# A change to a kernel

A Trainium2 kernel in raw Bass. Each change is traced through the code before it is run; then its result is given, and at the end why.

## The inputs

From the reference program:

~~~python
kernel_name = 'mk_xattn_ffn_d2_seqx_r8_52f7ee'
~~~

The reference program's inputs, by name, type and shape:

~~~text
x: float32 [8, 256, 128]
ctx_1024: float32 [8, 256, 128]
mask_Bx1xSxS2_ik1: int32 [8, 1, 256, 256]
L0_xattn_Wq: float32 [128, 128]
L0_xattn_bq: float32 [128]
L0_xattn_Wk: float32 [128, 128]
L0_xattn_bk: float32 [128]
L0_xattn_Wv: float32 [128, 128]
L0_xattn_bv: float32 [128]
L0_xattn_Wo: float32 [128, 128]
L0_xattn_bo: float32 [128]
L0_ffn_w1: float32 [512, 128]
L0_ffn_conv_w: float32 [512, 1, 3]
L0_ffn_conv_b: float32 [512]
L0_ffn_w2: float32 [128, 512]
L1_xattn_Wq: float32 [128, 128]
L1_xattn_bq: float32 [128]
L1_xattn_Wk: float32 [128, 128]
L1_xattn_bk: float32 [128]
L1_xattn_Wv: float32 [128, 128]
L1_xattn_bv: float32 [128]
L1_xattn_Wo: float32 [128, 128]
L1_xattn_bo: float32 [128]
L1_ffn_router_w: float32 [8, 128]
L1_ffn_fc1_w: float32 [8, 512, 128]
L1_ffn_fc2_w: float32 [8, 128, 512]
~~~

## The kernel

This version passes the check below. Parts that the changes do not touch are left out, as marked.

~~~python
import numpy as np
import concourse.bass as bass
from concourse import mybir
from contextlib import ExitStack
# ... lines 5 to 10 stand in the diff
ACT = mybir.ActivationFunctionType
AX = mybir.AxisListType
P = 128
DMA = 16
LN_EPS = 1e-5
QUANT_EPS = 1e-5
ROUND = 1.5 * 2.0 ** 23
MASK_A, MASK_B = 625.0 * 512.0, 3125.0
assert MASK_A * MASK_B == 1e9
STEPS = {
    "pv": (5, 5),
    "router": (None, 1),
    "ctx": (1, 1),
    "max1": (0, 2),
    "qk": (3, 3),
    "v": (7, 5),
    "mask": (None, 8),
    "max0": (11, 11),
    "x": (10, 15),
    "outT": (2, 3),
    "normT": (5, 7),
    "y": (8, 8),
    "a_log": (None, 0),
    "a_ctx": (2, 1),
    "a_max1": (0, 1),
    "a_out1": (0, 0),
    "a_qk": (3, 3),
    "a_v": (8, 6),
    "a_norm": (6, 7),
    "a_out0": (9, 9),
    "a_mask": (None, 7),
    "a_max0": (11, 11),
    "a_x": (9, 15),
    "d_norm": (3, 3),
    "d_qk": (5, 4),
    "d_res": (9, 9),
    "d_ln": (11, 12),
# ... lines 48 to 50 left out
def build(nc, inp, out):
    NB, S, D = inp["mask"].shape[1], inp["mask"].shape[4], inp["x"].shape[2]
    NT = S // P
# ... lines 54 to 77 left out
    with ExitStack() as ctx:
# ... lines 79 to 91 left out
        BANKS_HEAD = (0, 2)
# ... lines 93 to 102 left out
        minus_half = sb("minus_half", [P, NB * NT])
# ... lines 104 to 157 left out
        e_base = sb("e_base", [P, E])
        r_log = [sb(f"r_log{r}", [P, NT, E]) for r in range(2)]
        r_top = sb("r_top", [P, NT, 8])
        r_idx = sb("r_idx", [P, NT, 8], U32)
        r_gap = sb("r_gap", [P, NT])
        r_pick = sb("r_pick", [P, 2, NT, E])
        r_member = [sb(f"r_member{r}", [P, NT, E], BF16) for r in range(2)]
        r_before = [sb(f"r_before{r}", [P, NT + 1, E], BF16) for r in range(2)]
        r_rank = sb("r_rank", [P, NT + 1, E])
        r_place = sb("r_place", [P, NT, E])
        r_chosen = sb("r_chosen", [P, 2, NT, E])
        r_slot = sb("r_slot", [P, 2, NT], U32)
        NR = E + TILES
        t_num = sb("t_num", [1, NR], I32)
        t_iota = sb("t_iota", [1, NR])
        t_limit = sb("t_limit", [1, 2, NTT])
        t_upto = sb("t_upto", [1, E, E])
        t_cmp = sb("t_cmp", [1, E, NTT])
        t_sums = sb("t_sums", [1, E, E])
        t_count = sb("t_count", [1, 2, E])
        t_end = sb("t_end", [1, 2, E])
        t_done = sb("t_done", [1, 3, E])
        t_move = sb("t_move", [1, E])
        t_shift = sb("t_shift", [1, E])
        t_step = sb("t_step", [1, E])
        t_first = sb("t_first", [1, LATE])
        t_past = sb("t_past", [1, LATE, E - 1])
        t_prod = sb("t_prod", [1, LATE, E - 1])
        t_red = sb("t_red", [1, 2, LATE])
        t_tab = [sb(f"t_tab{w}", [1, 2, LATE], I32) for w in range(2)]
        x_ring = sb("x_ring", [P, RING, ROW])
        m_xT = sb("m_xT", [P, 2, P])
        m_w = sb("m_w", [P, WR, EH])
        m_h = sb("m_h", [P, 2, EC, P])
        y_back = k_blocks[0][:, :, :, :].rearrange("p s j k -> p (s j k)").bitcast(F32).rearrange(
            "p (g k f) -> p g k f", g=NG, k=2)
# ... lines 194 to 199 stand in the diff
        fa_last = sb("fa_last", [P, NT])
        xn_all = probs[:, 0, :, :, :].rearrange("p j k q -> p (j k q)").rearrange("p (n d) -> p n d", d=D)
        q_dram = [nc.dram_tensor(f"q_dram{r}", (H, HR, S), F32).ap() for r in range(2)]
        k_dram = [nc.dram_tensor(f"k_dram{r}", (H, 3 * DH, S), F32).ap() for r in range(2)]
        slots_dram = nc.dram_tensor("slots_dram", (SLOTS, ROW), F32).ap()
        y_dram = nc.dram_tensor("y_dram", (2 * NTOK, D), F32).ap()
        held = sem("held")
        x_loaded = [sem(f"x_loaded{part}") for part in range(3)]
        ctx_loaded = [sem("ctx_loaded0"), sem("ctx_loaded1")]
        wqk_loaded, wvo_loaded, w1_loaded = sem("wqk_loaded"), sem("wvo_loaded"), sem("w1_loaded")
        bias_loaded, bo_loaded = sem("bias_loaded"), sem("bo_loaded")
        ffn_loaded, conv_loaded = sem("ffn_loaded"), sem("conv_loaded")
        minus_loaded = [sem("minus_loaded0"), sem("minus_loaded1")]
        experts_loaded = sem("experts_loaded")
        x_rest = sem("x_rest")
        v_ready = sem("v_ready")
        zero_stored = sem("zero_stored")
        out_stored = sem("out_stored")
        const_ready = sem("const_ready")
        cast_ready = sem("cast_ready")
        stack_zeroed = [sem("stack_zeroed0"), sem("stack_zeroed1")]
        bias_ready, bo_sum = sem("bias_ready"), sem("bo_sum")
        x_biased = sem("x_biased")
        wq_scaled = sem("wq_scaled")
        f_stat, f_tern = sem("f_stat"), sem("f_tern")
        consts = sem("consts")
        class Ln:
            def __init__(self, n):
                self.st = sem(n + "_ln_stats")
                self.rstd = sem(n + "_ln_rstd")
                self.xn = sem(n + "_ln_xn")
                if n in ("a0", "f0"):
                    self.q = sem(n + "_ln_quant")
                self.xT = sem(n + "_ln_xT")
                if n != "a1":
                    self.xs = sem(n + "_ln_xT_sb")
        class Att:
            def __init__(self, n):
                s = lambda x: sem(n + "_" + x)
                self.qk_ps, self.qk_hi, self.qk_lo = s("qk_ps"), s("qk_hi"), s("qk_lo")
                self.to_dram = s("to_dram")
                self.stack = [s("stack_half0"), s("stack_half1")]
                self.v_ps, self.v_sb = s("v_ps"), s("v_sb")
                self.s_ps, self.s_max = s("s_ps"), s("s_max")
# ... lines 244 to 258 left out
                self.r_gap, self.r_half, self.r_w = s("router_gap"), s("router_tanh"), s("router_weight")
# ... lines 260 to 263 left out
        ln_pre, ln_a0, ln_f0, ln_a1 = Ln("pre"), Ln("a0"), Ln("f0"), Ln("a1")
        att = [Att("a0"), Att("a1")]
        fa_kept = sem("fa_kept")
        h_ps, h_act = sem("h_ps"), sem("h_act")
        h_mid, h_conv = sem("h_mid"), sem("h_conv")
        g_ps, g_stat, g_round, g_int = sem("g_ps"), sem("g_stat"), sem("g_round"), sem("g_int")
# ... lines 270 to 282 left out
        def bodies(eng, body, part, between={}):
# ... lines 284 to 299 left out
        def misc_bank(l, b):
            if l == 1 and isinstance(b, int) and b < 0:
                return BANKS_HEAD[b + 2]
# ... lines 303 to 319 left out
        def pre_apply(eng, part, applied):
            for n in PRE_TILES[part]:
                last = eng.tensor_scalar(xn_all[:, n, :], x_res[:, n, :], ln_mv[:, n, 0:1], ln_rstd[:, n:n + 1],
                                         ALU.subtract, ALU.mult)
            last.then_inc(applied, 1)
        def ln_stats(eng, s, b, produced):
# ... lines 326 to 330 left out
            if s is ln_f0 and b > 0:
# ... lines 332 to 335 left out
        def ln_power(eng, s, b):
# ... lines 337 to 339 left out
            eng.tensor_tensor(ln_rstd[:, 0:NT], ln_ve[:, 0:NT], minus_half[:, 0:NT], ALU.pow).then_inc(s.rstd, 1)
        def ln_apply(eng, s, b, add_bias=None):
            eng.wait_ge(s.rstd, b * 2 + 2)
            eng.wait_ge(s.xT, b)
            for i in range(NT):
                last = eng.tensor_scalar(xn[:, i, :], x_tile(b, i), ln_mv[:, i, 0:1], ln_rstd[:, i:i + 1],
                                         ALU.subtract, ALU.mult)
# ... lines 347 to 358 left out
        def quantise_rows(eng, s, b):
            hold(eng, s.q, b * 6 + 3)
            for i in range(NT):
                last = eng.tensor_scalar(xn[:, i, :], xn[:, i, :], qa[:, i, 2:3], ROUND, ALU.mult, ALU.add)
            last.then_inc(s.q, 1)
            hold(eng, s.q, b * 6 + 4)
            eng.tensor_scalar(xn[:, :, :], xn[:, :, :], ROUND + 127.0, ROUND - 128.0, ALU.min, ALU.max).then_inc(s.q, 1)
            hold(eng, s.q, b * 6 + 5)
            for i in range(NT):
                last = eng.tensor_scalar(xn[:, i, :], xn[:, i, :], ROUND, qa[:, i, 1:2], ALU.subtract, ALU.mult)
# ... lines 369 to 376 left out
            q_src = q_dram[r].rearrange("(s j) w q -> (j w) s q", j=HPS)
            eng.dma_start(q_stack[r][:, sets, :].bitcast(F32), q_src[:, sets, :]).then_inc(a.stack[half], DMA)
            for j in range(HPS):
                k_src = k_dram[r].rearrange("(s j) w q -> j w s q", j=HPS)[j]
                eng.dma_start(k_blocks[r][j * HR + DH:(j + 1) * HR, sets, j, :].bitcast(F32),
                              k_src[:, sets, :]).then_inc(a.stack[half], DMA)
        def parts_store(eng, a, r):
            eng.dma_start(q_dram[r][:, DH:HR, :].rearrange("h w q -> h (w q)"),
                          qk_parts[:, 0:3, :].bitcast(F32).rearrange("p t q -> p (t q)")).then_inc(a.to_dram, DMA)
            eng.dma_start(k_dram[r][:, :, :].rearrange("h w q -> h (w q)"),
                          qk_parts[:, 3:6, :].bitcast(F32).rearrange("p t q -> p (t q)")).then_inc(a.to_dram, DMA)
        def max_loads(eng, a, b, r, half):
            eng.wait_ge(a.mT_sb, b * 2 + half + 1)
            for part in range(2):
                eng.dma_start(q_stack[r][part:part + (HPS - 1) * HR + 1:HR, 2 * half:2 * half + 2, :].bitcast(F32),
                              maxT[part * HPS:(part + 1) * HPS, half, :, :]).then_inc(a.m_in[half], DMA)
        def mask_load(eng, a, b):
            eng.dma_start(mask_in[:, :, :, :], inp["mask"][:, b, :, :, :]).then_inc(a.k_in, DMA)
        def minus_load(eng, r):
            for j in range(HPS):
                rows_j = slice(j * HR, j * HR + 2)
                eng.dma_start(k_blocks[r][rows_j, :, j, :].bitcast(F32),
                              minus[rows_j, None, :].to_broadcast([2, SETS, S])).then_inc(minus_loaded[r], DMA)
        def in_packs(s):
            return len([j for j in range(TILES) if j // PACK % PACKS == s])
        def pack_landed(j):
            g = j // PACK
            return landed[g % PACKS], (g // PACKS * PACK + min(PACK, TILES - g * PACK)) * DMA
        def table_values(eng, part, row):
            n = (EARLY, LATE)[part]
            top = ((E - 1) * EW, SLOTS - P)[row]
            _, values = nc.values_load_multi_w_load_instructions(
                t_tab[part][0:1, row, 0:n], engines=[eng.engine], min_val=0, max_val=top,
                skip_runtime_bounds_check_because="sums of counts that add up to two for each token")
            return values
        def attention_sync(eng, l, part, between={}):
# ... lines 413 to 419 stand in the diff
                elif l == 1 and two_ahead(l, b) and after(b, -1):
                    eng.wait_ge(a.k_q, b + 2)
                    eng.wait_ge(a.k_k, b + 2)
                    mask_load(eng, a, b + 2)
                if exists(b + 1) and (l == 1 or after(b, -1)):
                    if exists(b - 1):
                        eng.wait_ge(a.t_ps, b * 16)
                    stack_loads(eng, a, b + 1, 1 - r, 1)
                if exists(b):
                    max_loads(eng, a, b, r, 1)
                if two_ahead(l, b):
                    eng.wait_ge(a.qk_lo, b + 3)
                    if after(b, -1):
                        for half in range(2):
                            eng.wait_ge(a.stack[half], (b + 1) * 5 * DMA)
                    else:
                        for half in range(2):
                            eng.wait_ge(att[0].stack[half], NB * 5 * DMA)
                    parts_store(eng, a, r)
                    hold(eng, a.to_dram, (b + 3) * 2 * DMA)
                    if exists(b):
                        eng.wait_ge(a.t_ps, b * 16 + 8)
                    else:
                        eng.wait_ge(att[0].t_ps, NB * 16)
                    stack_loads(eng, a, b + 2, r, 0)
                if exists(b + 1):
                    max_loads(eng, a, b + 1, 1 - r, 0)
            bodies(eng, body, part, between)
        @block.sync
        def _(eng):
            def x_load(part):
                t = slice(part * NT, (part + 1) * NT if part < 2 else NB * NT)
                eng.dma_start(x_res[:, t, :], inp["x"][:, t, :]).then_inc(x_loaded[part], DMA)
            a = att[0]
            x_load(0)
            eng.dma_start(b_all[:, :], inp["b"]).then_inc(bias_loaded, DMA)
            x_load(1)
            eng.wait_ge(const_ready, 2)
            for r in range(2):
                eng.dma_start(q_dram[r][:, 0:DH, :], zeros[:, :]).then_inc(zero_stored, DMA)
            x_load(2)
            eng.dma_start(w_all[:, 2:4, :], inp["w"][:, 2:4, :]).then_inc(wvo_loaded, DMA)
            eng.wait_ge(const_ready, 3)
            eng.wait_ge(stack_zeroed[0], 2)
            minus_load(eng, 0)
            eng.dma_start(w_all[:, 4:8, :], inp["w"][:, 4:8, :]).then_inc(w1_loaded, DMA)
            eng.dma_start(bo_all[:, :, :].rearrange("p l d -> p (l d)"),
                          inp["bo"].partition_broadcast(P)).then_inc(bo_loaded, DMA)
            eng.dma_start(ffn_w[:, :, :], inp["ffn_w"]).then_inc(ffn_loaded, DMA)
            eng.wait_ge(a.qk_lo, 1)
            parts_store(eng, a, 0)
            eng.wait_ge(zero_stored, 2 * DMA)
            hold(eng, a.to_dram, 2 * DMA)
            for half in range(2):
                stack_loads(eng, a, 0, 0, half)
            eng.wait_ge(stack_zeroed[1], 2)
            minus_load(eng, 1)
            eng.wait_ge(a.qk_lo, 2)
            parts_store(eng, a, 1)
            eng.dma_start(ctxT[:, 2:NB, :], inp["ctxT"][:, 2:NB, :]).then_inc(ctx_loaded[1], DMA)
            hold(eng, a.to_dram, 4 * DMA)
            eng.wait_ge(a.stack[0], 5 * DMA)
            stack_loads(eng, a, 1, 1, 0)
            eng.dma_start(conv[:, :, :], inp["conv"]).then_inc(conv_loaded, DMA)
            eng.dma_start(conv_rows[:, :, :].rearrange("p k h -> p (k h)"),
# ... lines 485 to 490 stand in the diff
                              [P, SLOTS // P // RING, RING * ROW])).then_inc(zero_stored, DMA)
            eng.dma_start(experts[:, :], inp["experts"].rearrange("p e w f -> p (e w f)")).then_inc(experts_loaded, DMA)
            attention_sync(eng, 1, "head")
            attention_sync(eng, 1, "main 1")
            def rows_load(j, first):
                g = j // PACK
                if g >= PACKS and j % PACK == 0:
                    eng.wait_ge(y_out[g % PACKS], g // PACKS * PACK * DMA)
                eng.dma_start(x_ring[:, j % RING, :], slots_dram[bass.ds(first, P), :]).then_inc(landed[g % PACKS], DMA)
            a = att[1]
            eng.wait_ge(t_ready, 1)
            firsts = table_values(eng, 0, 1)
            eng.wait_ge(a.scattered, EARLY_B * 2 * NT * DMA)
            for j in range(EARLY):
                rows_load(j, firsts[j])
            eng.wait_ge(t_ready, 2)
            firsts = table_values(eng, 1, 1)
            eng.wait_ge(a.scattered, NB * 2 * NT * DMA)
            for j in range(EARLY, TILES):
                rows_load(j, firsts[j - EARLY])
            for s in range(PACKS):
                eng.wait_ge(y_out[s], in_packs(s) * DMA)
            y_src = y_dram.rearrange("(k p n) d -> p k (n d)", k=2, p=P)
            for g in range(NG):
                eng.dma_start(y_back[:, g, :, :], y_src[:, :, g * GT * D:(g + 1) * GT * D]).then_inc(landed[g], DMA)
            for g in range(NG):
                eng.wait_ge(y_added, 2 * g + 2)
                eng.dma_start(out[:, g * GT:(g + 1) * GT, :], x_res[:, g * GT:(g + 1) * GT, :]).then_inc(out_stored, DMA)
            eng.wait_ge(out_stored, NG * DMA)
        def route_members(eng, t, r):
            a = att[1]
            eng.wait_ge(a.r_top, 3 * t + 3)
            eng.tensor_tensor(r_gap[:, :], r_top[:, :, 0], r_top[:, :, 1], ALU.subtract).then_inc(a.r_gap, 1)
            if after(t, 0):
                eng.wait_ge(a.rank_ps, t)
            eng.tensor_tensor(r_member[r][:, :, :], r_pick[:, 0, :, :], r_pick[:, 1, :, :], ALU.add).then_inc(a.r_member, 1)
# ... lines 527 to 541 left out
        def route_weights(eng, t, r):
            a = att[1]
            eng.wait_ge(a.r_half, t + 1)
            for k in range(2):
                last = eng.tensor_scalar(rows[:, r, k, :, D + 1], r_gap[:, :], (0.5, -0.5)[k], 0.5, ALU.mult, ALU.add)
# ... lines 547 to 596 left out
        def attention_gpsimd(eng, l, part, between={}):
# ... lines 598 to 628 left out
            def max_parts(b, half):
# ... lines 630 to 636 left out
                eng.tensor_tensor(lo, src, hi.bitcast(F32), ALU.subtract).then_inc(a.m_split, 1)
            bodies(eng, body, part, between)
        @block.gpsimd
        def _(eng):
# ... lines 641 to 646 left out
            eng.memset(minus_half[:, :], -0.5).then_inc(const_ready, 1)
# ... lines 648 to 650 left out
            def pre_power(part):
# ... lines 652 to 655 left out
                eng.tensor_tensor(ln_rstd[:, t], ln_ve[:, t], minus_half[:, t], ALU.pow).then_inc(ln_pre.rstd, 1)
# ... lines 657 to 665 left out
            def ternary():
                eng.wait_ge(f_tern, 4)
                eng.wait_ge(conv_loaded, 3 * DMA)
                eng.tensor_scalar(ffn_w[:, :, :], ffn_w[:, :, :], ROUND, 1.0, ALU.subtract, ALU.min).then_inc(f_tern, 1)
# ... lines 670 to 706 left out
            for b in range(NB):
                ln_power(eng, ln_f0, b)
                ln_apply(eng, ln_f0, b, bo[1])
            attention_gpsimd(eng, 1, "main 1")
            moe_gpsimd(eng)
        def conv_middle(eng, b, r):
            eng.wait_ge(h_ps, b * 2 + 2)
            if after(b, 1):
                eng.wait_ge(h_act, 2 * (b - 1))
# ... lines 716 to 731 left out
        def ffn_silu(eng, b, r, half):
# ... lines 733 to 742 left out
            last.then_inc(h_act, 1)
        def pre_copy(eng, group, batches):
            eng.wait_ge(ln_pre.xT, group + 1)
            eng.activation(xnT_all[:, batches, :].rearrange("p b t -> p (b t)"),
                           ps[:, BANKS_PRE["x"][group], 0:(batches.stop - batches.start) * S], ACT.Copy).then_inc(ln_pre.xs, 1)
        def high_parts(eng, l, bank):
            for w, bias in enumerate((bq[l], bk[l])):
                last = eng.activation(qk_parts[:, 4 * w:4 * w + 2, :],
                                      ps[:, bank, None, w * S:(w + 1) * S].to_broadcast([P, 2, S]),
                                      ACT.Identity, bias=bias[:, 0:1])
            last.then_inc(att[l].qk_hi, 1)
# ... lines 754 to 780 left out
        def gap_tanh(eng, t):
            a = att[1]
            eng.wait_ge(a.r_gap, t + 1)
            eng.activation(r_gap[:, :], r_gap[:, :], ACT.Tanh, scale=0.5).then_inc(a.r_half, 1)
# ... lines 785 to 799 left out
        def attention_scalar(eng, l, part, between={}):
            a, at = att[l], AT[l]
            s = (ln_a0, ln_a1)[l]
            def body(b, r):
                for n in range(H):
                    if exists(b):
# ... lines 806 to 808 left out
                        eng.activation(probs[:, n // HPS % 2, n % HPS, :, :].rearrange("p k q -> p (k q)"),
                                       ps[:, head_bank(BANKS_T, n)[0], :], ACT.Exp).then_inc(a.p_sb, 1)
                    if l == 0 and n == at["a_x"] and exists(b - 2):
                        eng.wait_ge(s.xT, b - 1)
                        eng.activation(one(xnT_all, b - 2), ps[:, BANK_M, 0:S], ACT.Copy).then_inc(s.xs, 1)
# ... lines 814 to 831 left out
                    if n == at["a_qk"] and two_ahead(l, b):
                        eng.wait_ge(a.qk_ps, b + 3)
                        if after(b, -2):
                            eng.wait_ge(a.to_dram, (b + 2) * 2 * DMA)
# ... lines 836 to 876 left out
                               ACT.Silu).then_inc(m_act, 1)
            def y_copy(j):
                eng.wait_ge(m_y_ps, j + 1)
                eng.wait_ge(m_xT_ps, j + 1)
                eng.activation(x_ring[:, j % RING, 0:D], ps[:, BANK_Y[j % 2], 0:D], ACT.Copy,
                               scale=x_ring[:, j % RING, D + 1:D + 2]).then_inc(m_y_sb, 1)
            def step(j):
                if j + 2 < TILES:
                    token_copy(j + 2)
                if j + 1 < TILES:
                    silu(j + 1)
                y_copy(j)
            token_copy(0)
            eng.wait_ge(a.pv, NB * 4)
            eng.wait_ge(a.oT_ps, (NB - 1) * 2)
            eng.activation(o_raw[:, 1, :], ps[:, BANK_O[1], 0:S], ACT.Copy).then_inc(a.o_sb, 1)
            logits_copy(eng, NB - 2, 0)
            token_copy(1)
            silu(0)
            step(0)
            eng.wait_ge(a.nT_ps, NB)
            eng.activation(o_normT[:, :], ps[:, BANK_O[1], 0:S], ACT.Copy).then_inc(a.nT_sb, 1)
            gap_tanh(eng, NB - 2)
            step(1)
            rank_copy(eng, NB - 2)
            step(2)
            step(3)
            router_input(eng, NB - 1)
            step(4)
            logits_copy(eng, NB - 1, 1)
            step(5)
            step(6)
            gap_tanh(eng, NB - 1)
            rank_copy(eng, NB - 1)
            for j in range(7, TILES):
                step(j)
# ... lines 913 to 919 stand in the diff
            def int_copy(b):
                for i in range(NT):
                    eng.wait_ge(gi_ps, b * NT + NT)
                    eng.wait_ge(fy_ps, b)
                    eng.activation(f_intT[:, i, :, :].rearrange("p c t -> p (c t)"),
                                   ps[:, 6, i * 256:(i + 1) * 256].bitcast(BF16), ACT.Copy).then_inc(gi_sb, 1)
            def xT_copy(b):
                eng.wait_ge(ln_f0.xT, b + 1)
                eng.activation(one(xnT_all, b), ps[:, 6, 0:S], ACT.Copy).then_inc(ln_f0.xs, 1)
            def step(b, r):
                if exists(b + 1):
                    conv_middle(eng, b + 1, 1 - r)
                    ffn_silu(eng, b + 1, 1 - r, 0)
                if exists(b - 1):
                    int_copy(b - 1)
                if exists(b):
                    rounding(b)
                if exists(b + 1):
                    ffn_silu(eng, b + 1, 1 - r, 1)
                if exists(b - 2):
                    xT_copy(b - 2)
            a = att[1]
            ffn_steps(eng, step, {1: lambda: attention_scalar(eng, 0, "tail")})
            conv_middle(eng, NB - 2, 0)
            ffn_silu(eng, NB - 2, 0, 0)
            int_copy(NB - 4)
            rounding(NB - 3)
            ffn_silu(eng, NB - 2, 0, 1)
            eng.wait_ge(a.qk_ps, 1)
            high_parts(eng, 1, BANKS_HEAD[0])
            xT_copy(NB - 5)
            conv_middle(eng, NB - 1, 1)
            ffn_silu(eng, NB - 1, 1, 0)
            int_copy(NB - 3)
# ... lines 954 to 966 stand in the diff
            max_copy(eng, 1, 0, 0)
        @block.scalar
        def _(eng):
            eng.dma_start(w_all[:, 0:2, :], inp["w"][:, 0:2, :]).then_inc(wqk_loaded, DMA)
            eng.dma_start(ctxT[:, 0:2, :], inp["ctxT"][:, 0:2, :]).then_inc(ctx_loaded[0], DMA)
            def stack_zeros(half):
                eng.activation(k_blocks[1][:, 2 * half:2 * half + 2, :, :].rearrange("p s j q -> p (s j) q"),
                               zeros[:, None, :].to_broadcast([P, 2 * HPS, S]), ACT.Copy).then_inc(stack_zeroed[1], 1)
            a = att[0]
            eng.wait_ge(const_ready, 2)
            stack_zeros(0)
            eng.wait_ge(bias_loaded, DMA)
            eng.activation(b_all[:, 0:2], b_all[:, 0:2], ACT.Copy, scale=QSCALE).then_inc(bias_ready, 1)
            eng.wait_ge(wqk_loaded, DMA)
            eng.activation(wq[0], wq[0], ACT.Copy, scale=QSCALE).then_inc(wq_scaled, 1)
            pre_copy(eng, 0, slice(0, 1))
            eng.wait_ge(a.qk_ps, 1)
            eng.wait_ge(bias_ready, 1)
            high_parts(eng, 0, BANKS_PRE["qk"][0])
            pre_copy(eng, 1, slice(1, 2))
            stack_zeros(1)
            for l in range(2):
                eng.activation(bv_wide[:, l, :], zeros[:, 0:P], ACT.Identity, bias=bv[l][:, 0:1]).then_inc(bias_ready, 1)
            eng.wait_ge(a.qk_ps, 2)
            eng.wait_ge(a.to_dram, 2 * DMA)
            high_parts(eng, 0, BANKS_PRE["qk"][1])
            eng.wait_ge(w1_loaded, DMA)
            eng.activation(wq[1], wq[1], ACT.Copy, scale=QSCALE).then_inc(wq_scaled, 1)
            eng.wait_ge(f_tern, 2)
            for w in range(2):
                eng.activation(ffn_w[:, w, :], ffn_w[:, w, :], ACT.Copy, scale=wq_stat[:, 6 + w:7 + w],
                               bias=ROUND).then_inc(f_tern, 1)
            eng.wait_ge(v_ready, 4)
            attention_scalar(eng, 0, "main 0")
            ffn_scalar(eng)
            attention_scalar(eng, 1, "rest 1")
# ... lines 1003 to 1020 left out
        def residual_stats(eng, l, t):
# ... lines 1022 to 1025 left out
            else:
                eng.wait_ge(ln_f0.q, t + 1)
# ... lines 1028 to 1030 left out
        def masked_max(eng, t, n):
# ... lines 1032 to 1034 left out
            hold(eng, a.s_ps, t * 16 + n + 1)
# ... lines 1036 to 1041 left out
        def low_parts(eng, l, t, bank):
            a = att[l]
            eng.wait_ge(a.qk_hi, t + 1)
            for w, bias in enumerate((bq[l], bk[l])):
                last = eng.scalar_tensor_tensor(out=qk_parts[:, 2 + w, :], in0=ps[:, bank, w * S:(w + 1) * S],
                                                scalar=bias[:, 0:1], in1=qk_parts[:, 1 + 3 * w, :].bitcast(F32),
                                                op0=ALU.add, op1=ALU.subtract)
            last.then_inc(a.qk_lo, 1)
        def attention_vector(eng, l, part, between={}):
            a, at = att[l], AT[l]
            s = (ln_a0, ln_a1)[l]
            def body(b, r):
                for n in range(H):
                    if exists(b + 1):
                        if l == 0:
                            eng.wait_ge(a.s_ps, (b + 1) * 16 + n + 1)
# ... lines 1058 to 1066 left out
                    if n == at["d_qk"] and two_ahead(l, b):
                        low_parts(eng, l, b + 2, misc_bank(l, b))
# ... lines 1069 to 1082 left out
        def ln_rows(eng, t, r):
# ... lines 1084 to 1086 left out
            for i in range(NT):
                last = eng.tensor_scalar(rows[:, r, 0, i, 0:D], x_tile(t, i), ln_mv[:, i, 0:1], ln_rstd[:, i:i + 1],
                                         ALU.subtract, ALU.mult)
# ... lines 1090 to 1107 left out
        def tile_table(eng, part):
# ... lines 1109 to 1119 left out
            if part == 1:
                eng.tensor_tensor(t_count[:, 1, :], t_count[:, 1, :], t_done[:, 2, :], ALU.subtract).then_inc(t_op, 1)
# ... lines 1122 to 1152 left out
            eng.tensor_tensor(t_done[:, 1, :], t_end[:, 0, :], t_count[:, 0, :], ALU.subtract).then_inc(t_op, 1)
# ... lines 1154 to 1156 left out
            eng.tensor_tensor(t_done[:, 2, :], t_done[:, 0, :], t_done[:, 1, :], ALU.subtract).then_inc(t_op, 1)
            eng.wait_ge(t_op, 13)
            eng.tensor_tensor(t_move[:, 0:E - 1], t_done[:, 2, 1:E], t_done[:, 2, 0:E - 1], ALU.subtract).then_inc(t_op, 1)
# ... lines 1160 to 1182 left out
            weight_copy(7)
            router_top(eng, NB - 1, 1)
            weight_copy(8)
            weight_copy(9)
            tile_table(eng, 1)
            eng.wait_ge(t_ready, 2)
            weight_at += list(table_values(eng, 1, 0))
            for j in range(10, TILES):
                weight_copy(j)
            for g in range(NG):
                eng.wait_ge(landed[g], (in_packs(g) + 1) * DMA)
                part = x_res[:, g * GT:(g + 1) * GT, :].rearrange("p n d -> p (n d)")
                eng.tensor_tensor(part, part, y_back[:, g, 0, :], ALU.add).then_inc(y_added, 1)
                eng.wait_ge(y_added, 2 * g + 1)
                eng.tensor_tensor(part, part, y_back[:, g, 1, :], ALU.add).then_inc(y_added, 1)
        def ffn_vector(eng):
            def keep_factors(b):
                if after(b, 0):
                    eng.wait_ge(fx_new, b)
                eng.wait_ge(g_stat, b * 5 + 5)
                eng.tensor_copy(fa_last[:, :], fa[:, 2, :]).then_inc(fa_kept, 1)
            def quant_scale(b):
                for i in range(NT):
                    eng.wait_ge(g_ps, b * NT + i + 1)
                    last = eng.tensor_reduce(fa[:, 0, i:i + 1], ps[:, 4 + i, :], AX.X, ALU.max, apply_absolute_value=True)
                    last.then_inc(g_stat, 1)
                eng.wait_ge(g_stat, b * 5 + 2)
                if after(b, 0):
                    eng.wait_ge(g_round, b * NT)
                eng.tensor_scalar(fa[:, 3, :], fa[:, 0, :], QUANT_EPS, 1.0 / 127.0, ALU.max, ALU.mult).then_inc(g_stat, 1)
                eng.wait_ge(g_stat, b * 5 + 3)
                if after(b, 0):
                    eng.wait_ge(fa_kept, b)
                eng.reciprocal(fa[:, 1, :], fa[:, 3, :]).then_inc(g_stat, 1)
                eng.tensor_scalar(fa[:, 2, :], fa[:, 3, :], wq_stat[:, 3:4], None, ALU.mult).then_inc(g_stat, 1)
            def quant_clip(b):
# ... lines 1219 to 1229 stand in the diff
                for i in range(NT):
                    last = eng.scalar_tensor_tensor(out=x_tile(b, i), in0=ps[:, 7, i * P:(i + 1) * P],
                                                    scalar=fa_last[:, i:i + 1], in1=x_tile(b, i), op0=ALU.mult, op1=ALU.add)
                last.then_inc(fx_new, 1)
                ln_stats(eng, ln_f0, b, (fx_new, b + 1))
            def step(b, r):
                if exists(b - 1):
                    keep_factors(b - 1)
                quant_scale(b)
                if exists(b + 1):
                    conv_sides(eng, b + 1, 1 - r)
                quant_clip(b)
                if exists(b - 1):
                    residual(b - 1)
            ffn_steps(eng, step, {1: lambda: attention_vector(eng, 0, "tail")})
            step(NB - 3, 1)
            low_parts(eng, 1, 0, BANKS_HEAD[0])
# ... lines 1247 to 1252 stand in the diff
            masked_max(eng, 0, 1)
            masked_max(eng, 0, 2)
# ... lines 1255 to 1261 stand in the diff
        def _(eng):
            eng.memset(k_blocks[0][:, 0:2, :, :].bitcast(F32), 0.0).then_inc(stack_zeroed[0], 1)
            def pre_stats(part):
                tiles = range(part * NT, (part + 1) * NT if part < 2 else NB * NT)
                eng.wait_ge(x_loaded[part], DMA)
                for n in tiles:
                    last = eng.bn_stats(ln_st[:, n, :], x_res[:, n, :])
                last.then_inc(ln_pre.st, 1)
                eng.wait_ge(ln_pre.st, part * 2 + 1)
                for n in tiles:
                    last = eng.bn_aggr(ln_mv[:, n, :], ln_st[:, n, :])
                last.then_inc(ln_pre.st, 1)
            pre_stats(0)
            eng.wait_ge(ln_pre.rstd, 2)
            pre_apply(eng, 0, ln_pre.xn)
            pre_stats(1)
            for r in range(2):
                eng.memset(v_aug[r][:, :, :], 0.0).then_inc(v_ready, 1)
            eng.wait_ge(ln_pre.rstd, 4)
            pre_apply(eng, 1, ln_pre.xn)
            eng.wait_ge(v_ready, 2)
            for r in range(2):
                eng.memset(v_heads[r][:, :, :, DH:DA], 1.0).then_inc(v_ready, 1)
            low_parts(eng, 0, 0, BANKS_PRE["qk"][0])
            pre_stats(2)
            eng.wait_ge(const_ready, 4)
            eng.tensor_scalar(neg_mask_eye[:, :], ident[:, :], -MASK_A, None, ALU.mult).then_inc(cast_ready, 1)
            eng.tensor_copy(ident_bf[:, :], ident[:, :])
            eng.wait_ge(ffn_loaded, DMA)
            for w in range(2):
                eng.tensor_reduce(wq_stat[:, w:w + 1], ffn_w[:, w, :], AX.X, ALU.add,
                                  apply_absolute_value=True).then_inc(f_stat, 1)
            low_parts(eng, 0, 1, BANKS_PRE["qk"][1])
            eng.wait_ge(bo_sum, 2)
            eng.wait_ge(bo_loaded, DMA)
            for l in range(2):
# ... lines 1298 to 1310 left out
        def qk_products(eng, l, t, bank):
            eng.matmul(ps[:, bank, 0:S], wq[l][:, :], one(xnT_all, t), start=True, stop=True)
            eng.matmul(ps[:, bank, S:2 * S], wk[l][:, :], one(ctxT, t), start=True, stop=True).then_inc(att[l].qk_ps, 1)
# ... lines 1314 to 1328 left out
        def scores(eng, l, b, r, n):
# ... lines 1330 to 1341 left out
            mm.then_inc(a.s_ps, 1)
        def ffn_hidden(eng, b, r, half):
            if after(b, 1):
                eng.wait_ge(h_act, 2 * (b - 1))
# ... lines 1346 to 1357 left out
        def weighted_v(eng, l, b, r, st):
# ... lines 1359 to 1368 left out
            elif st == 2 and l == 1:
                eng.wait_ge(ln_f0.xs, NB)
# ... lines 1371 to 1378 left out
        def attention_tensor(eng, l, part, between={}):
            a, at = att[l], AT[l]
            s = (ln_a0, ln_a1)[l]
            src_ln = (ln_pre, ln_f0)[l]
            M = BANK_M
            def body(b, r):
                if l == 0 and isinstance(b, int) and b == 0:
                    eng.wait_ge(ln_pre.xs, 5)
# ... lines 1387 to 1399 left out
            def shifted(b, r, n):
# ... lines 1401 to 1403 left out
                if l == 1 and n == 0:
                    eng.wait_ge(a.k_k, b + 1)
                    if b == 0:
                        eng.wait_ge(h_act, 2 * NB)
# ... lines 1408 to 1418 left out
            def extras(b, r, n):
# ... lines 1420 to 1436 left out
                if n == at["qk"] and two_ahead(l, b):
# ... lines 1438 to 1441 left out
                    if l == 1:
                        eng.wait_ge(src_ln.xs, b + 3)
                    qk_products(eng, l, b + 2, M)
# ... lines 1445 to 1453 left out
                if l == 0 and n == at["x"] and exists(b - 2):
                    if exists(b + 1):
                        eng.wait_ge(a.v_sb, b + 2)
                    else:
                        eng.wait_ge(s.xs, b - 2)
                    xn_transposes(eng, s, b - 2, M, 0, (s.q, (b - 1) * 6))
                if n == at["max0"] and exists(b + 1):
                    if l == 1:
                        eng.wait_ge(a.v_sb, b + 2)
                    else:
                        eng.wait_ge(*((s.xs, b - 1) if exists(b - 2) else (a.v_sb, b + 2)))
# ... lines 1465 to 1561 left out
            tokens(0)
            router_logits(eng, NB - 2)
            eng.wait_ge(experts_loaded, DMA)
            up(0)
            tokens(1)
            out_transposes(eng, 1, NB - 1)
            step(0)
            norm_transposes(eng, 1, NB - 1)
            step(1)
            projection(eng, 1, NB - 1)
            eng.wait_ge(a.r_log, NB - 1)
            rank_sums(eng, NB - 2, 0)
            step(2)
            step(3)
            eng.wait_ge(a.rank_sb, NB - 1)
            row_transposes(eng, NB - 1, 1)
            step(4)
            router_logits(eng, NB - 1)
            step(5)
            step(6)
            eng.wait_ge(a.r_log, NB)
            rank_sums(eng, NB - 1, 1)
            for j in range(7, EARLY - 1):
                step(j)
            eng.wait_ge(t_ready, 2)
            weight_at += list(table_values(eng, 1, 0))
            for j in range(EARLY - 1, TILES):
                step(j)
        def ffn_tensor(eng):
            def act_transposes(b):
                eng.wait_ge(h_act, 2 * (b + 1))
                for i in range(NT):
                    eng.wait_ge(g_round, b * NT)
                    for c in range(FC):
                        mm = eng.transpose(ps[:, 4 + i, c * P:(c + 1) * P], f_act[:, c, i * P:(i + 1) * P], ident[:, :])
                    mm.then_inc(g_ps, 1)
            def int_transposes(b):
# ... lines 1599 to 1605 stand in the diff
                        mm = eng.transpose(bank[:, c * P:(c + 1) * P], f_int[:, i, c * P:(c + 1) * P], ident_bf[:, :])
                    mm.then_inc(gi_ps, 1)
            def output(b):
                eng.wait_ge(gi_sb, b * NT + NT)
                if b > 0:
                    eng.wait_ge(fx_new, b)
                for i in range(NT):
                    for c in range(FC):
                        mm = eng.matmul(ps[:, 7, i * P:(i + 1) * P], f_intT[:, i, c, :], w2[:, c, :],
                                        start=(c == 0), stop=(c == FC - 1))
                mm.then_inc(fy_ps, 1)
            def tokens(b):
                eng.wait_ge(gi_sb, min(b + 2, NB) * NT)
                if b > 0:
                    eng.wait_ge(ln_f0.xs, b)
                xn_transposes(eng, ln_f0, b, 6, 0, (ln_f0.xn, b + 1))
            def step(b, r):
                if exists(b - 1):
                    int_transposes(b - 1)
                if exists(b + 2):
                    ffn_hidden(eng, b + 2, r, 0)
                    ffn_hidden(eng, b + 2, r, 1)
                if exists(b - 1):
                    output(b - 1)
                if exists(b - 2):
                    tokens(b - 2)
                if exists(b + 1):
                    act_transposes(b + 1)
            eng.wait_ge(att[0].o_norm, NB * 2)
            act_transposes(0)
            ffn_hidden(eng, 1, 1, 1)
            a = att[1]
            ffn_steps(eng, step, {1: lambda: attention_tensor(eng, 0, "tail")})
            int_transposes(NB - 4)
            ffn_hidden(eng, NB - 1, 1, 0)
            ffn_hidden(eng, NB - 1, 1, 1)
            eng.wait_ge(h_act, 2 * (NB - 2) + 1)
            eng.wait_ge(wq_scaled, 2)
            eng.wait_ge(ln_f0.xs, 1)
            qk_products(eng, 1, 0, BANKS_HEAD[0])
            output(NB - 4)
            tokens(NB - 5)
            act_transposes(NB - 2)
            int_transposes(NB - 3)
# ... lines 1650 to 1655 stand in the diff
            output(NB - 2)
# ... lines 1657 to 1665 stand in the diff
            tokens(NB - 2)
            for n in range(5, 8):
                scores(eng, 1, 0, 0, n)
            eng.wait_ge(fx_new, NB)
            value_products(eng, 1, 0)
            scores(eng, 1, 0, 0, 8)
            tokens(NB - 1)
            for n in range(9, 12):
                scores(eng, 1, 0, 0, n)
            eng.wait_ge(a.v_sb, 1)
            max_transposes(eng, 1, 0, 0)
            for n in range(12, H):
                scores(eng, 1, 0, 0, n)
        @block.tensor
        def _(eng):
            a = att[0]
            eng.wait_ge(const_ready, 4)
            eng.wait_ge(ln_pre.xn, 1)
            pre_transposes(eng, 0, PRE_TILES[0])
            eng.wait_ge(wqk_loaded, DMA)
            eng.wait_ge(wq_scaled, 1)
            eng.wait_ge(ctx_loaded[0], DMA)
            eng.wait_ge(ln_pre.xs, 1)
            qk_products(eng, 0, 0, BANKS_PRE["qk"][0])
            eng.wait_ge(ln_pre.xn, 2)
            pre_transposes(eng, 1, PRE_TILES[1])
            eng.wait_ge(ln_pre.xs, 2)
            qk_products(eng, 0, 1, BANKS_PRE["qk"][1])
            eng.wait_ge(bias_ready, 3)
            eng.wait_ge(wvo_loaded, DMA)
            eng.wait_ge(w1_loaded, DMA)
            for l in range(2):
                eng.matmul(ps[:, BANKS_PRE["bo"], l * D:(l + 1) * D], bv_wide[:, l, :], wo[l][:, :],
                           start=True, stop=True).then_inc(bo_sum, 1)
            eng.wait_ge(const_ready, 6)
            eng.wait_ge(f_stat, 2)
            eng.matmul(ps[:, BANKS_PRE["mean"], 0:2], mean_ones[:, :], wq_stat[:, 0:2], start=True, stop=True).then_inc(f_stat, 1)
# ... lines 1703 to 1746 left out
~~~

## The check

Each version is built for the chip and then run in the instruction-level simulator with its race detector on. The run must end, and the outputs must be finite and agree with the reference within bounds. A version can fail by a data race, a semaphore race, a deadlock, NaN or inf, wrong values, a read of memory that it has not written, or a refusal by the build. The simulator fills memory that was never written with NaN and refuses most reads of bytes that still belong to an earlier tile. The race detector takes semaphore waits and drains, with what follows from them, as order. Queue order serves between TensorE's matmuls and transposes, except in the row-tile case below; on another engine it does not order a compute instruction's write after an earlier compute instruction's read, whatever the distance. It also counts as data races, when nothing orders them, two engines on one PSUM bank and 32-partition quadrant, reads included; two matmuls from different row tiles of one tiling mode into one bank and quadrant; and two Pool instructions in which different Q7 cores both read or both write the same 16 partitions, the cores being counted from each operand's start partition. A wait on an engine's compute instruction covers its earlier compute instructions. Most reads of SBUF or PSUM bytes last written under another tensor's name are refused, padding included.

## Change 1, to the kernel above

~~~diff
--- before.py
+++ after.py
@@ -5,6 +5,7 @@
 F32 = mybir.dt.float32
 F32R = mybir.dt.float32r
 BF16 = mybir.dt.bfloat16
+I16 = mybir.dt.int16
 I32 = mybir.dt.int32
 U32 = mybir.dt.uint32
 ALU = mybir.AluOpType
@@ -194,6 +195,7 @@
         f_act = probs[:, 0, 2:4, :, :].rearrange("p j k q -> p (j k q)").rearrange("p (c t) -> p c t", c=FC)
         f_round = probs[:, 1, 0:2, :, :].rearrange("p j k q -> p (j k q)").rearrange("p (i h) -> p i h", i=NT)
         conv_out = sb("conv_out", [P, 2, 2, S])
+        f_whole = f_round.bitcast(I16).rearrange("p i (h w) -> p i h w", w=2)[:, :, :, 0]
         f_int = sb("f_int", [P, NT, FF], BF16)
         f_intT = sb("f_intT", [P, NT, FC, P], BF16)
         fa = sb("fa", [P, 4, NT])
@@ -413,7 +415,6 @@
             a = att[l]
             def body(b, r):
                 if l == 1 and b == -2:
-                    mask_load(eng, a, 0)
                     eng.wait_ge(a.k_q, 1)
                     eng.wait_ge(a.k_k, 1)
                     mask_load(eng, a, 1)
@@ -485,6 +486,7 @@
                           inp["conv_rows"].partition_broadcast(P)).then_inc(conv_loaded, DMA)
             eng.dma_start(routerT[:, :], inp["router"]).then_inc(conv_loaded, DMA)
             attention_sync(eng, 0, "main 0")
+            mask_load(eng, att[1], 0)
             eng.wait_ge(consts, 1)
             eng.dma_start(slots_dram.rearrange("(p t r) w -> p t (r w)", p=P, r=RING),
                           x_ring[:, None, :, :].rearrange("p o r w -> p o (r w)").to_broadcast(
@@ -913,7 +915,7 @@
         def ffn_scalar(eng):
             def rounding(b):
                 eng.wait_ge(g_stat, b * 5 + 5)
-                eng.wait_ge(g_int, b * 2 * NT)
+                eng.wait_ge(g_int, b * NT)
                 for i in range(NT):
                     eng.activation(f_round[:, i, :], ps[:, 4 + i, :], ACT.Copy, scale=fa[:, 1, i:i + 1],
                                    bias=ROUND).then_inc(g_round, 1)
@@ -954,13 +956,14 @@
             rounding(NB - 2)
             ffn_silu(eng, NB - 1, 1, 1)
             xT_copy(NB - 4)
+            eng.activation(r_gap[:, :], minus_half[:, 0:NT], ACT.Exp)
+            eng.wait_ge(a.qk_ps, 2)
+            eng.wait_ge(a.to_dram, 2 * DMA)
+            high_parts(eng, 1, BANKS_HEAD[1])
             int_copy(NB - 2)
             rounding(NB - 1)
             xT_copy(NB - 3)
             int_copy(NB - 1)
-            eng.wait_ge(a.qk_ps, 2)
-            eng.wait_ge(a.to_dram, 2 * DMA)
-            high_parts(eng, 1, BANKS_HEAD[1])
             xT_copy(NB - 2)
             value_copy(eng, 1, 0)
             xT_copy(NB - 1)
@@ -1219,11 +1222,7 @@
                 for i in range(NT):
                     eng.wait_ge(g_round, b * NT + i + 1)
                     eng.wait_ge(gi_ps, b * NT)
-                    eng.tensor_scalar(f_round[:, i, :], f_round[:, i, :], ROUND, 127.0, ALU.subtract,
-                                      ALU.min).then_inc(g_int, 1)
-                for i in range(NT):
-                    eng.wait_ge(g_int, b * 2 * NT + i + 1)
-                    eng.tensor_scalar(f_int[:, i, :], f_round[:, i, :], -128.0, None, ALU.max).then_inc(g_int, 1)
+                    eng.tensor_scalar(f_int[:, i, :], f_whole[:, i, :], 127.0, -128.0, ALU.min, ALU.max).then_inc(g_int, 1)
             def residual(b):
                 eng.wait_ge(fy_ps, b + 1)
                 eng.wait_ge(fa_kept, b + 1)
@@ -1247,6 +1246,7 @@
             step(NB - 2, 0)
             keep_factors(NB - 2)
             quant_scale(NB - 1)
+            low_parts(eng, 1, 1, BANKS_HEAD[1])
             quant_clip(NB - 1)
             masked_max(eng, 0, 0)
             residual(NB - 2)
@@ -1255,7 +1255,6 @@
             keep_factors(NB - 1)
             masked_max(eng, 0, 3)
             residual(NB - 1)
-            low_parts(eng, 1, 1, BANKS_HEAD[1])
             for n in range(4, H):
                 masked_max(eng, 0, n)
         @block.vector
@@ -1599,7 +1598,7 @@
                 if b > 1:
                     eng.wait_ge(ln_f0.xs, b - 1)
                 for i in range(NT):
-                    eng.wait_ge(g_int, b * 2 * NT + NT + i + 1)
+                    eng.wait_ge(g_int, b * NT + i + 1)
                     eng.wait_ge(gi_sb, b * NT)
                     bank = ps[:, 6, i * 256:(i + 1) * 256].bitcast(BF16)
                     for c in range(FC):
@@ -1650,6 +1649,8 @@
             output(NB - 3)
             tokens(NB - 4)
             act_transposes(NB - 1)
+            eng.wait_ge(ln_f0.xs, 2)
+            qk_products(eng, 1, 1, BANKS_HEAD[1])
             int_transposes(NB - 2)
             scores(eng, 1, 0, 0, 0)
             scores(eng, 1, 0, 0, 1)
@@ -1657,9 +1658,6 @@
             tokens(NB - 3)
             scores(eng, 1, 0, 0, 2)
             int_transposes(NB - 1)
-            eng.wait_ge(h_act, 2 * (NB - 1) + 1)
-            eng.wait_ge(ln_f0.xs, 2)
-            qk_products(eng, 1, 1, BANKS_HEAD[1])
             scores(eng, 1, 0, 0, 3)
             output(NB - 1)
             scores(eng, 1, 0, 0, 4)
~~~

### Trace

1. Hunks in order.
- `I16` is added.
- `f_whole` is added, an int16 view of `f_round` in `probs`.
- `mask_load(…, 0)` moves from the head body to just after `attention_sync(eng, 0, "main 0")`. It touches `mask_in` and `k_in` of layer 1.
- `rounding` waits on `g_int` at `b * NT`.
- ACT gains an `Exp` from `minus_half` into `r_gap`, and `high_parts(eng, 1, BANKS_HEAD[1])` moves up with its waits on `qk_ps` and `to_dram`.
- `quant_clip` becomes one instruction per tile.
- `low_parts(eng, 1, 1, …)` moves up between `quant_scale(NB - 1)` and `quant_clip(NB - 1)`.
- `int_transposes` gets a new `g_int` count.
- PE moves `qk_products(eng, 1, 1, …)`, PSUM bank 2, to after `act_transposes(NB - 1)`, and its `h_act` wait is removed.

2. Value of the int16 view. `f_round` holds fp32 n + 1.5·2^23, whose bits are 0x4B400000 + n. The low 16 bits are n in two's complement: n = -3 gives 0x4B3FFFFD, low half -3. With `fa[:, 1]` about 127/absmax, |n| stays near 127, far inside int16. Is half 0 the low one? Splitting `(h w)` with w=2 and taking index 0 gives the lower address, the low bytes of a little-endian word. Min 127 then max -128 matches the old order. The integers are exact in the fp32 ALU and in bf16. Values agree.

3. Legality of the view. `[P, NT, FF]` bitcast to 16 bits is `[P, NT, 2*FF]`, then `[P, NT, FF, 2]`, and index 0 leaves a step of 4 bytes. It lies in SBUF, starts on a multiple of 2, and the Trainium skill's SBUF page asks only for element alignment. Step 2 merely loses the packed DVE mode. The name under the bytes is still `probs`, and `rounding` writes it first. Output `f_int` is bf16 in SBUF.

4. `g_int` counts, with NT=2. Old: 4 per batch; new: 2.
- Batch 0: `rounding(0)` waits 0, the clips raise it to 1 and 2, and `int_transposes(0)` waits 1 and 2.
- Batch 1: `rounding(1)` waits 2, so both readers of `f_round` are finished. The clips give 3 and 4, and the transposes wait 3 and 4.
- Last: `rounding(NB-1)` waits (NB-1)·2, produced by `quant_clip(NB-2)`.

No printed wait keeps the factor 2·NT.

5. The removed DVE wait `b * 2 * NT + i + 1` guarded a read of the first clip's result in `f_round`. That intermediate no longer exists. Is `f_int` overwritten too early? `gi_ps >= b * NT` still precedes the write, so the previous batch's transposes are complete. The ACT producer is covered by `g_round, b * NT + i + 1`.

6. Later reuse of `probs` by layer 1's `Exp` on ACT: `int_copy(NB-1)` waits `gi_ps` at NB·NT, whose transposes waited for all `g_int`. ACT is therefore after every read of `f_whole`.

7. The added `Exp`. Shapes are `[P, NT]` to `[P, NT]`. `minus_half` comes from the Pool memset. ACT's preceding `xT_copy(NB-4)` waits on a PE transpose, which waited on Pool's `ln_f0.xn`, issued well after the memset, so the read is ordered. Can the write of `r_gap` meet Pool's `r_gap` write in `route_members`? That one waits `r_top`, downstream of logits that ACT copies later in its own queue, and an increment of a later ACT instruction covers this one. The following ACT functions are Copy and Identity, and the value 0.607 is never consumed.

8. Bank 2 on PE. The removed wait was `h_act >= 2*(NB-1)+1`. In the new place `act_transposes(NB-1)` has just waited `h_act >= 2*NB`, which is stronger. `ln_f0.xs >= 2` moved along, and `wq_scaled` was awaited before the first head product. `qk_ps` still goes 1, then 2. The banks of `scores` are left out; scores against this product is PE against PE, which queue order serves outside row tiles.

9. Does the new ACT order deadlock? Take NB=8 as a trial. ACT: `ffn_silu(7, half 1)` brings `h_act` to 16, and `xT_copy(4)` waits `tokens(4)`. PE has issued `output(5)` and `tokens(4)` before `act_transposes(7)`. That needs `h_act` 16 and `g_round` 14, from `rounding(6)`, which ACT issued earlier. Then `xs >= 2` holds, since `xT_copy(4)` makes it 5. So `qk_ps` reaches 2 with no need for the moved-after `int_copy(6)` or `rounding(7)`.

10. ACT also waits `to_dram >= 2*DMA`. SP stores the parts after `qk_lo >= 1`, from DVE's `low_parts(eng, 1, 0, …)`, issued before `step(NB-2)`. It also waits for layer 0's stacks, and `k_q >= 1` and `k_k >= 1`. The writers of `k_q` and `k_k` for batch 0 are left out. They are absent from the printed ACT and DVE FFN tails. Were they behind Pool's whole `ln_f0` loop, the loop would need `fx_new` of NB and hence `rounding(NB-1)`, a cycle. No printed line puts them there, and the mask load is now issued earlier.

11. DVE: `quant_scale(7)` waits `g_ps` 16, from `act_transposes(7)`; `fa_kept` 7 is given by `keep_factors(6)`. `low_parts` then waits `qk_hi` 2, from the moved `high_parts`, which precedes `rounding(7)`. `quant_clip(7)` waits `g_round` 15 and 16, produced next by ACT, and `gi_ps` 14 from `int_transposes(6)`, which needs `gi_sb` 12 from `int_copy(5)`, already issued. The chain moves.

12. `qk_parts` reuse. Is batch 0 overwritten while SP stores it? `high_parts` waits both stores at 32, and `low_parts` follows through `qk_hi`. The ACT and DVE reads of bank 2 are ordered by the same semaphore, so they cannot collide. The second layer-1 store waits `qk_lo >= 2`, simply met sooner, and retains its stack waits.

13. The moved mask load. Layer 0's printed body loads no mask, so this remains the first `mask_in` load. What left its front is `consts >= 1`; the zero store and experts DMA were not awaited. Whether `mask_in` shares bytes with another buffer is left out. `mask_load(eng, a, 1)` still waits `k_q` and `k_k`, so each `k_in` increment is ordered against its wait.

14. Weighing: the int16 path is exact and its counts close. The riskiest new access is the early write of bank 2, closed by `eng.wait_ge(h_act, 2 * (b + 1))` in `act_transposes(NB - 1)`. What stays open is unseen: the producers of `k_q` and `k_k`, and the place of `mask_in`. The forecast is a pass, with deadlock the leading alternative.

Verdict before the run: it passes the check (chance of passing: 79 in 100).

### Result

The version failed with a semaphore race.

~~~text
SemaphoreRace: SP (I-305) increments semaphore 183:a1_stack_half0 from 80 to 96 and is not ordered after PE (I-7353)'s wait for it >= 80, which can be met by SP (I-288) (incremented it to 32), SP (I-289) (incremented it to 48), SP (I-290) (incremented it to 64), SP (I-291) (incremented it to 80) and also by SP (I-289) (incremented it to 48), SP (I-290) (incremented it to 64), SP (I-291) (incremented it to 80) and this update: on hardware the wait may pass after either.
~~~

## Trying a fix

PE (I-7353) waits for `a1_stack_half0` >= 80: five loads of 16 each for layer 1's batch 0. SP (I-305) raises it from 80 to 96, hence begins `stack_loads(eng, a, b + 2, r, 0)` at `b = -1`, batch 1. Its 16 could stand in for an unfinished batch-0 load. SP reaches it after `qk_lo` >= 2. Before the change, `low_parts(eng, 1, 1, BANKS_HEAD[1])` followed `masked_max(0, 3)`, thus PE's early scores, where the wait likely stands. The moved `low_parts` precedes `masked_max(0, 0)`, so that order is gone; the retained waits on `att[0].stack` concern layer 0. SP must see batch 0's 80 first. Layer 0's prologue does so with `eng.wait_ge(a.stack[0], 5 * DMA)`; doing likewise here keeps the early projection. Half 1 keeps its order through `max_loads`.

~~~diff
--- before.py
+++ after.py
@@ -443,4 +443,5 @@
                     else:
                         eng.wait_ge(att[0].t_ps, NB * 16)
+                        eng.wait_ge(a.stack[0], (b + 2) * 5 * DMA)
                     stack_loads(eng, a, b + 2, r, 0)
                 if exists(b + 1):
~~~

At `b = -1` the wait is for 80, so batch 1's increments are ordered after those that PE's wait counts; at `b = -2` it is for 0 and passes at once. The 80 comes from loads already issued by SP at `b = -2`, which need no later instruction, so no new deadlock arises. What remains is a second fault behind this one: the early mask load or another order that the late `low_parts` used to lend. Chance of passing: 85 in 100.

The patched version passed the check.

The run confirms that `eng.wait_ge(a.stack[0], (b + 2) * 5 * DMA)` removes the race and brings no deadlock; the patched version was not run on a chip. It cures the fault: in half 0, batch 0's loads have landed before batch 1's are issued, so the two no longer overlap there. Moving `low_parts` behind `masked_max(0, 0)` is another place, untried. "Half 1 keeps its order through `max_loads`" rests on left-out bodies.

## Why change 1 failed

The rule behind the message: an increment that a wait did not count is safe when it is ordered after that wait, or after the increments that the wait counted. The `qk_lo` wait gave the first order before the change, if PE's left-out wait stands at or before its early scores: DVE's `masked_max` holds on `s_ps`, and PE issued `qk_products(eng, 1, 1, …)` after `scores` 0 to 2. The patch gives the second.

A chip can be harmed (not run). The Trainium skill's DMA page says that with two DMAs in flight on one semaphore, the later one's early engine completions can fill the count; here that would leave stale operands in the scores.

The trace in hindsight. Step 12 stopped short at "simply met sooner, and retains its stack waits": the store does keep them, but they do not make an earlier `qk_lo` harmless. The printed wait there is on layer 0's semaphore, as step 10 had noted. The step closed at `parts_store` without following SP to `stack_loads(eng, a, b + 2, r, 0)`.

Steps 8 to 11 followed the earlier `qk_ps` and `qk_hi`, but tested them only for bank reuse and deadlock. They did not ask what the old, late `qk_lo` ordered. The new place of `low_parts` before `masked_max(eng, 0, 0)` would have raised the question, although PE's wait itself is left out. Step 14 therefore misjudged the risk: it named the early write of bank 2 as the riskiest access and deadlock as the leading alternative, and did not weigh a semaphore race on the stack loads.

Step 13's order on `k_in` rests on left-out lines, but the patched version passed with the mask load left where the change put it.

To carry over. When a producer moves ahead of other work, list every wait on its semaphore and check what each waiter then increments. For a DMA semaphore shared by successive loads, where a wait counts the earlier load but not the next, confirm that the earlier load has landed in full, or that its waiter has passed, before the next load is issued.
